# A change to a kernel

A Trainium2 kernel in raw Bass. Each change is traced through the code before it is run; then its result is given, and at the end why.

## The inputs

From the reference program:

~~~python
kernel_name = 'mk_conv_attn_hybrid_d4_conv_nchw96_c62a26'
~~~

The reference program's inputs, by name, type and shape:

~~~text
x: float32 [4, 96, 64, 64]
L0_conv_ln_g: float32 [2, 96]
L0_conv_ln_b: float32 [2, 96]
L0_conv_in_w: float32 [2, 96, 384]
L0_conv_conv_w: float32 [2, 192, 4]
L0_conv_conv_b: float32 [2, 192]
L0_conv_xproj_w: float32 [2, 192, 38]
L0_conv_dt_w: float32 [2, 6, 192]
L0_conv_dt_b: float32 [2, 192]
L0_conv_A_log: float32 [2, 192, 16]
L0_conv_Dp: float32 [2, 192]
L0_conv_out_w: float32 [2, 192, 96]
L0_conv_gp_w: float32 [96, 96]
L0_conv_gp_b: float32 [96]
L0_conv_fus_w: float32 [96, 192]
L0_conv_fus_b: float32 [96]
L0_conv_bn_g: float32 [96]
L0_conv_bn_b: float32 [96]
L1_conv_w3: float32 [96, 1, 3, 3]
L1_conv_b3: float32 [96]
L1_conv_w5: float32 [96, 1, 5, 5]
L1_conv_b5: float32 [96]
L1_conv_w7: float32 [96, 1, 7, 7]
L1_conv_b7: float32 [96]
L1_conv_wf: float32 [96, 288, 1, 1]
L1_conv_bf: float32 [96]
L2_attn_Wqkv: float32 [96, 288]
L2_attn_bqkv: float32 [288]
L2_attn_Wff: float32 [96, 96]
L2_attn_bff: float32 [96]
L2_ffn_W1: float32 [384, 96]
L2_ffn_b1: float32 [384]
L2_ffn_W2: float32 [96, 384]
L2_ffn_b2: float32 [96]
L3_attn_Wqkv: float32 [96, 288]
L3_attn_bqkv: float32 [288]
L3_attn_Wff: float32 [96, 96]
L3_attn_bff: float32 [96]
L3_ffn_W1: float32 [384, 96]
L3_ffn_b1: float32 [384]
L3_ffn_W2: float32 [96, 384]
L3_ffn_b2: float32 [96]
~~~

## The kernel

This version passes the check below. Parts that the changes do not touch are left out, as marked.

~~~python
import numpy as np
import concourse.bass as bass
from concourse import mybir
from contextlib import ExitStack
FP32 = mybir.dt.float32
FP16 = mybir.dt.float16
BF16 = mybir.dt.bfloat16
FP8 = mybir.dt.float8e5
ALU = mybir.AluOpType
ACT = mybir.ActivationFunctionType
AXIS = mybir.AxisListType
BATCH, C, SIDE = 4, 96, 64
TOKENS = SIDE * SIDE
DIN, STATES, TAPS, RANK = 2 * C, 16, 4, 6
CHUNK = 512
CHUNKS = TOKENS // CHUNK
GROUPS = 3
HALF = 64
STEP_UNITS = STATES * GROUPS
H_RING, P_RING, RING = 8, 8, 5
SAVED_AT_ONCE = 4
B_BANKS, Y_BANKS = 4, 2
SUM_LAG = 5
B_LEAD, DECAY_LEAD = 3, 4
POOL_UNITS, POOL_LEAD, B_RING = (19, 23, 27, 31, 35, 47), 4, 2
# ... lines 26 to 32 left out
C_FROM, DT_ROW = DT_AT + 2 * RANK, 2 * BC_ROWS
EPS = 1e-5
LN_EXP_SET = "natural_log_exp_and_others"
ORDER = []
# ... lines 37 to 66 left out
def due(slots, at):
    return [i for i, slot in enumerate(slots) if slot == at]
MEAN, VAR, OUT, X_FIRST, G2, Z_FIRST, PROJ, STEP, STEP2 = range(9)
def bank_uses():
    table, count = {}, [0, 0]
    for w in range(-1, STEPS + 1):
        norm, rest = [MEAN, VAR], [X_FIRST, G2, Z_FIRST, PROJ, STEP, STEP2]
# ... lines 74 to 97 left out
def b_landings(load):
    return sum(2 if POOL_UNITS[i % POOLED] >= 2 * STATES else 1 for i in range(load % B_RING, load + 1, B_RING))
# ... lines 100 to 107 stand in the diff
            @block.sync
            def _(sp):
                for tile, src in pairs:
                    sp.dma_start(tile, src).then_inc(loaded, 16)
                for tile, src, landed in ahead:
                    sp.dma_start(tile, src).then_inc(landed, 16)
                sp.wait_ge(loaded, 16 * len(pairs))
        nc.sync.sem_clear(loaded)
# ... lines 116 to 123 stand in the diff
        identity = sb("identity", [128, 128])
        mean_w = sb("mean_w", [C, C])
# ... lines 126 to 133 left out
        cols = sb("cols", [128, 2, GROUPS, 3])
# ... lines 135 to 164 left out
        prod = sb("prod", [128, P_RING, CHUNK])
        carry = sb("carry", [128, 4, STEP_UNITS])
        bpsum = ctx.enter_context(nc.psum_tensor("bpsum", [128, B_BANKS, CHUNK], FP32))
        ypsum = ctx.enter_context(nc.psum_tensor("ypsum", [128, Y_BANKS, CHUNK], FP32))
        mm = ctx.enter_context(nc.psum_tensor("mm", [128, 2, CHUNK], FP32))
# ... lines 170 to 178 left out
        (x0_loaded, x1_loaded, c0_loaded, c1_loaded, c2_loaded, c3_loaded, b0_loaded, b1_loaded, rows_ready, rows_stored, b_moved,
# ... lines 180 to 184 left out
         bands_clear, bands_set, bands_stored, bands_spread) = sems
        c_loaded = (c0_loaded, c1_loaded, c2_loaded, c3_loaded)
        b_loaded = (b0_loaded, b1_loaded)
        bank_full, bank_read = (bank0_full, bank1_full), (bank0_read, bank1_read)
        x_loaded, f_stored = (x0_loaded, x1_loaded), (f0_stored, f1_stored)
# ... lines 190 to 196 stand in the diff
            (w_x_raw[:, :, :], dram["w_x"]), (w_z[:, :, :], dram["w_z"]),
            (w_proj[:, :, :, 0:BC_ROWS], dram["w_proj"][:, :, :, 0:BC_ROWS]),
            (w_proj[:, :, :, BC_ROWS:DT_ROW], dram["w_proj"][:, :, :, C_FROM:C_FROM + BC_ROWS]),
            (w_proj[:, :, :, DT_ROW:], dram["w_proj"][:, :, :, DT_AT:DT_AT + 2 * RANK]),
# ... lines 201 to 205 left out
        with nc.semaphore("a_exp") as a_exp, nc.semaphore("picked") as picked, nc.semaphore("w_turned") as w_turned, \
                nc.semaphore("turned_copied") as turned_copied, nc.semaphore("w_folded") as w_folded:
            turned = decay[0:C, 0, 0:2 * 128].rearrange("p (k n) -> p k n", k=2)
            with nc.Block() as block:
# ... lines 210 to 232 left out
                def _(pe):
                    for part in range(2):
                        last = pe.transpose(mm[0:C, 0, 128 * part:128 * part + 128], w_out[:, 1, part, :], identity[:, :])
                    last.then_inc(w_turned, 1)
                    pe.wait_ge(turned_copied, 1)
                    for part in range(2):
                        last = pe.matmul(mm[:, 1, C * part:C * part + C], turned[:, part, :], w_fus[:, :], start=True, stop=True)
                    last.then_inc(w_folded, 1)
                @block.scalar
                def _(act):
                    act.activation(decay_rate[:, :, :, :], decay_rate[:, :, :, :], ACT.Exp).then_inc(a_exp, 1)
                    act.wait_ge(w_turned, 1)
# ... lines 245 to 256 stand in the diff
            nc.sync.sem_clear(picked)
# ... lines 258 to 264 left out
        def broadcast_rows(queue, kind, k, g, first, count, tile, loaded):
            for r0, r1, b in (((0, 128, 0),), ((0, 128, 1),), ((0, HALF, 0), (HALF, 128, 1)))[g]:
                rows = bc_dram[k % 2, kind, b, first:first + count, :].rearrange("s n -> (s n)")
                queue.dma_start(tile[r0:r1], rows.unsqueeze(0).to_broadcast([r1 - r0, count * CHUNK])).then_inc(loaded, 16)
# ... lines 269 to 274 left out
        with nc.Block() as block:
            @block.sync
            def _(sp):
                def load_x(pair, c):
                    sp.dma_start(x_in[pair][:, :, :],
                                 dram["x"][:, 2 * pair:2 * pair + 2, c * CHUNK:c * CHUNK + CHUNK]).then_inc(x_loaded[pair], 16)
# ... lines 281 to 297 left out
                def finish(w):
# ... lines 299 to 301 left out
                    if layer == 1:
                        sp.dma_start(f_dram[:, 2 * pair:2 * pair + 2, (c + 1) * CHUNK:(c + 2) * CHUNK],
# ... lines 304 to 314 stand in the diff
                    load_c(i)
                for w in range(STEPS):
                    for at in range(C_LOADS):
# ... lines 318 to 322 left out
                        if i < STEPS * C_LOADS:
# ... lines 324 to 334 stand in the diff
            def _(pe):
# ... lines 336 to 720 left out
        nc.all_engine_barrier(sem_only=True)
# ... lines 722 to 729 stand in the diff
SQUARE_AFTER, ROOT_AFTER = (5, 3), 5
CENTER_AFTER, VARIANCE_AFTER, SCALE_AFTER = 1, 4, 6
TILE = 128
TILES = TOKENS // TILE
HEADS = 6
HEAD = C // HEADS
HIDDEN = 4 * C
# ... lines 737 to 749 stand in the diff
        wk = sb("wk", [C + 1, 2, C])
        wv = sb("wv", [C + 1, 2, C])
        wff = sb("wff", [C, 2, C])
        bff = sb("bff", [C + 1, 2, C])
        head_mask = sb("head_mask", [C, C])
        w1 = sb("w1", [C, 2, HIDDEN], FP8)
        w2 = sb("w2", [128, 2, THIRDS, C], FP8)
        b1 = sb("b1", [128, 2, THIRDS])
        b2 = sb("b2", [128, 2, 4, C])
# ... lines 759 to 764 stand in the diff
            group_mean = tmp("group_mean", [C, C])
            eps = tmp("eps2", [128, 1])
            scale0 = tmp("scale0", [C, 1])
            shift0 = tmp("shift0", [C, BATCH])
            gp_wt = tmp("gp_wt", [C, C])
            fus2 = tmp("fus2", [C, C])
            gpt = tmp("gpt", [C, 40])
# ... lines 772 to 812 stand in the diff
            const = gpt[:, 20:24]
            shifted = gpt[:, 24:28]
# ... lines 815 to 863 stand in the diff
                        pe.wait_ge(mean_ready, b + 1)
                        pe.matmul(tp[0:C, 0, 480 + b:481 + b], group_mean[:, :], small[:, b, 0:1],
                                  start=True, stop=True).then_inc(pre_mm, 1)
# ... lines 867 to 911 stand in the diff
                                   saturate=False)
                    act.activation(b8[:, 2 * THIRDS:].rearrange("p (l j n) -> p l j n", l=2, j=4), b2[:, :, :, :], ACT.Copy,
                                   saturate=False).then_inc(dev_cast, 1)
# ... lines 915 to 933 stand in the diff
                    def chain(ins):
                        count[0] += 1
# ... lines 936 to 948 stand in the diff
                            return small[:, b, i:i + 1]
                        dve.wait_ge(pre_mm, 2 * b + 1)
                        dve.wait_ge(mean_ready, b + 1)
                        chain(dve.tensor_copy(at(2), mean))
# ... lines 953 to 958 stand in the diff
                        chain(dve.reciprocal(at(6), at(5)))
                        chain(dve.tensor_tensor(at(7), at(2), at(6), ALU.mult))
                        dve.tensor_scalar(at(7), at(7), -1.0, None, ALU.mult).then_inc(gn_ready, 1)
                    for b in range(BATCH):
                        dve.bn_aggr(x_mean[:, b, :], x_stats[:, b, 0:CHUNKS, :].rearrange("p c k -> p (c k)"))
                        last = dve.bn_aggr(f_mean[:, b, :], f_stats[:, b, 1:, :].rearrange("p c k -> p (c k)"))
# ... lines 965 to 970 stand in the diff
                    chain(dve.tensor_tensor(shifted, f_mean[:, :, 0], const, ALU.add))
                    chain(dve.tensor_reduce(mu, shifted, AXIS.X, ALU.add))
                    chain(dve.tensor_scalar(mu, mu, 1.0 / BATCH, None, ALU.mult))
                    chain(dve.tensor_scalar(shifted, shifted, mu, None, ALU.subtract))
                    chain(dve.tensor_tensor(shifted, shifted, shifted, ALU.mult))
                    chain(dve.tensor_tensor(shifted, shifted, f_mean[:, :, 1], ALU.add))
                    chain(dve.tensor_reduce(var, shifted, AXIS.X, ALU.add))
                    dve.tensor_scalar(var, var, 1.0 / BATCH, EPS, ALU.mult, ALU.add).then_inc(var_ready, 1)
                    dve.wait_ge(root_ready, 1)
# ... lines 980 to 1004 stand in the diff
        dev = sb("dev_t", [128, TILES, C])
        haug = sb("haug", [128, 2, TILES, C + 1])
        h_t = sb("h_t", [C + 1, TOKENS])
# ... lines 1008 to 1013 left out
        out_rows = sb("out_rows", [C, 2, CHUNK])
# ... lines 1015 to 1018 left out
        handles = [ctx.enter_context(nc.semaphore(n)) for n in names]
# ... lines 1020 to 1022 left out
        group_loaded = (group0_loaded, group1_loaded, group2_loaded, group3_loaded)
        out_stored = (out0_stored, out1_stored)
# ... lines 1025 to 1037 left out
        for p in range(PHASES + 1):
# ... lines 1039 to 1050 left out
                fills[MLP_O, p, CHUNKS - 1] = len(fills)
            else:
# ... lines 1053 to 1058 stand in the diff
                def load_group(i):
# ... lines 1060 to 1076 stand in the diff
            def _(pe):
                def fuse(i):
                    if i >= 2:
# ... lines 1080 to 1088 stand in the diff
                    pe.wait_ge(x1_ready, i + 1)
                    for k in range(GROUP_TOKENS // TILE):
                        half, j = divmod(k, 4)
                        last = pe.transpose(convp[:, i % 2, half, j * C:j * C + C], x1[:, i % 2, k * TILE:(k + 1) * TILE],
                                            ident[0:C, 0:C])
                    last.then_inc(rows_full, 1)
                def turn(p, c, kind, rows):
# ... lines 1096 to 1098 left out
                    for j in range(4):
                        last = pe.transpose(tp[0:rows, fill % 2, j * TILE:(j + 1) * TILE], haug[:, p % 2, 4 * c + j, 0:rows],
# ... lines 1101 to 1274 left out
            def _(dve):
                count = [0]
                def chain(ins):
                    count[0] += 1
                    ins.then_inc(dve_step, 1)
                    dve.wait_ge(dve_step, count[0])
                def center(v):
# ... lines 1282 to 1291 left out
                    dve.tensor_tensor(dev[:, :, :], src, stat[:, 0, :].unsqueeze(2).to_broadcast([128, TILES, C]),
                                      ALU.subtract).then_inc(ln_centered, 1)
                def variance(v):
                    dve.wait_ge(ln_squared, v + 1)
                    chain(dve.tensor_reduce(stat[:, 1, :], haug[:, v % 2, :, 0:C], AXIS.X, ALU.add))
                    dve.tensor_scalar(stat[:, 1, :], stat[:, 1, :], 1.0 / C, LN_EPS, ALU.mult, ALU.add).then_inc(ln_var, 1)
                def scale(v):
                    dve.wait_ge(ln_root, v + 1)
                    chain(dve.reciprocal(stat[:, 2, :], stat[:, 2, :]))
                    dve.tensor_tensor(haug[:, v % 2, :, 0:C], dev[:, :, :], stat[:, 2, :].unsqueeze(2).to_broadcast([128, TILES, C]),
                                      ALU.mult).then_inc(ln_ready, 1)
                def add_input(i):
                    dve.wait_ge(conv_full, i + 1)
# ... lines 1305 to 1312 stand in the diff
                        center(p + 1)
                    for i in due(FUSE_PHASE, p):
                        add_input(2 * CONV_GROUPS + i)
# ... lines 1316 to 1318 left out
                    dve.tensor_copy(gram[:, 0, :], mp[0:C + 1, 0, 0:C + 1]).then_inc(gram_step, 1)
                    dve.wait_ge(small_mm, 4 * n + 1)
                    dve.tensor_copy(gram[:, 1, 0:C], mp[0:C + 1, 1, 0:C]).then_inc(gram_step, 1)
                    dve.wait_ge(small_mm, 4 * n + 2)
                    dve.tensor_tensor(gram[0:C, 2, 0:C], mp[0:C, 0, 0:C], head_mask[:, :], ALU.mult).then_inc(gram_step, 1)
# ... lines 1324 to 1329 left out
                    src = residual_of(p)
# ... lines 1331 to 1410 left out
        for g, parts in enumerate(spans):
# ... lines 1412 to 1430 left out
    for g, parts in enumerate(spans):
# ... lines 1432 to 1456 left out
def hybrid_kernel(nc, dram, out):
    f_dram = nc.dram_tensor("fused_map", (C, BATCH, CHUNK + TOKENS), FP32, kind="Internal").ap()
    x0_dram = nc.dram_tensor("x0_biased_map", (C, BATCH, TOKENS), FP32, kind="Internal").ap()
    with nc.sbuf_tensor("x_stats", [C, BATCH, CHUNKS + 1, 6], FP32) as x_stats, \
            nc.sbuf_tensor("f_stats", [C, BATCH, CHUNKS + 1, 6], FP32) as f_stats:
# ... lines 1462 to 1468 left out
    dram = {k[3:]: nc.dram_tensor(k, a.shape, mybir.dt.from_np(a.dtype), kind="ExternalInput").ap()
            for k, a in arrays.items()}
# ... lines 1471 to 1474 left out
~~~

## The check

Each version is built for the chip and then run in the instruction-level simulator with its race detector on. The run must end, and the outputs must be finite and agree with the reference within bounds. A version can fail by a data race, a semaphore race, a deadlock, NaN or inf, wrong values, a read of memory that it has not written, or a refusal by the build. The simulator fills memory that was never written with NaN and refuses most reads of bytes that still belong to an earlier tile. The race detector takes semaphore waits and drains, with what follows from them, as order. Queue order serves between TensorE's matmuls and transposes, except in the row-tile case below; on another engine it does not order a compute instruction's write after an earlier compute instruction's read, whatever the distance. It also counts as data races, when nothing orders them, two engines on one PSUM bank and 32-partition quadrant, reads included; two matmuls from different row tiles of one tiling mode into one bank and quadrant; and two Pool instructions in which different Q7 cores both read or both write the same 16 partitions, the cores being counted from each operand's start partition. A wait on an engine's compute instruction covers its earlier compute instructions. Most reads of SBUF or PSUM bytes last written under another tensor's name are refused, padding included.

## Change 1, to the kernel above

~~~diff
--- before.py
+++ after.py
@@ -100,8 +100,12 @@
 def c_landings(load):
     return sum(2 if i % C_LOADS >= 2 * C_LOADS // GROUPS else 1 for i in range(load % C_RING, load + 1, C_RING))
 SIDES = (3, 5, 7)
-TAP_AT, TAPS_ALL = (0, 3, 8), 15
-SPREAD_AT = (9, 13)
+ROW_BLOCKS, BLOCK_ROWS, EDGE = 4, 16, 3
+PATCH_ROWS, HALF_SIDE = BLOCK_ROWS + 2 * EDGE, SIDE // 2
+HALF_ROW = HALF_SIDE + EDGE
+PATCH, PATCH_OUT = 4 * PATCH_ROWS, 2 * BLOCK_ROWS * len(SIDES)
+TAP_ROWS, TAP_COLS = PATCH_ROWS + BLOCK_ROWS - 1, 9
+SPREAD_AT = 9
 def load_all(nc, pairs, ahead):
     with nc.semaphore("setup_loaded") as loaded:
         with nc.Block() as block:
@@ -116,8 +120,8 @@
         nc.all_engine_barrier(sem_only=True)
 def mamba_phase(nc, dram, f_dram, x_stats, f_stats):
     bc_dram = nc.dram_tensor("bc_map", (2, 2, 2, STATES, CHUNK), FP32, kind="Internal").ap()
-    tap_dram = nc.dram_tensor("tap_bands", (C, 2 * SIDE, TAPS_ALL), FP32, kind="Internal").ap()
-    dram["band_rows"] = nc.dram_tensor("band_rows", (C, SIDE, SIDE, TAPS_ALL), FP32, kind="Internal").ap()
+    tap_dram = nc.dram_tensor("tap_map", (C, TAP_COLS, TAP_ROWS * len(SIDES)), FP32, kind="Internal").ap()
+    dram["patch_rows"] = nc.dram_tensor("patch_rows", (PATCH, C, 2, PATCH_OUT), FP32, kind="Internal").ap()
     with ExitStack() as ctx:
         def sb(name, shape, dtype=FP32):
             return ctx.enter_context(nc.sbuf_tensor(name, shape, dtype))
@@ -190,7 +194,8 @@
         spare = states[0:C, :, :].rearrange("p r n -> p (r n)")
         conv_rows = spare[:, 0:2 * TAPS * DIN].rearrange("p (l k n) -> p l k n", l=2, k=TAPS)
         w_x_raw = spare[:, 2 * TAPS * DIN:2 * TAPS * DIN + 2 * DIN].rearrange("p (l n) -> p l n", l=2)
-        bands = prod[0:C, 0:4, :].rearrange("p r n -> p (r n)")[:, 0:2 * SIDE * TAPS_ALL].rearrange("p (q j) -> p q j", j=TAPS_ALL)
+        taps = prod[0:C, 0:2, :].rearrange("p r n -> p (r n)")[:, 0:TAP_COLS * TAP_ROWS * len(SIDES)] \
+            .rearrange("p (q r k) -> p q r k", q=TAP_COLS, k=len(SIDES))
         dw_taps = zpre[0:C, 0, 0:sum(side * side for side in SIDES)]
         load_all(nc, [
             (dw_taps, dram["dw"]), (identity[:, :], dram["identity"]), (mean_w[:, :], dram["mean_w"]),
@@ -245,12 +250,13 @@
                     act.activation(turned, mm[0:C, 0, 0:2 * 128].rearrange("p (k n) -> p k n", k=2), ACT.Copy).then_inc(turned_copied, 1)
                 @block.gpsimd
                 def _(pool):
-                    pool.memset(bands, 0.0).then_inc(bands_clear, 1)
+                    pool.memset(taps, 0.0).then_inc(bands_clear, 1)
                     pool.wait_ge(bands_clear, 1)
                     first = 0
                     for k, side in enumerate(SIDES):
                         for ky in range(side):
-                            pool.tensor_copy(bands[:, SIDE - 1 + side // 2 - ky, TAP_AT[k]:TAP_AT[k] + side],
+                            left = EDGE + 1 - side // 2
+                            pool.tensor_copy(taps[:, left:left + side, TAP_ROWS - 1 - BLOCK_ROWS - EDGE + 1 + side // 2 - ky, k],
                                              dw_taps[:, first:first + side]).then_inc(bands_set, 1)
                             first += side
             nc.sync.sem_clear(a_exp)
@@ -304,11 +310,16 @@
                                      fused[pair][:, :, :]).then_inc(f_stored[pair], 16)
                     elif c + 1 < CHUNKS:
                         load_x(pair, c + 1)
-                def spread_bands(row):
-                    sp.dma_start(dram["band_rows"][:, row, :, :].rearrange("c m j -> c (m j)"),
-                                 tap_dram[:, SIDE - 1 - row:2 * SIDE - 1 - row, :].rearrange("c m j -> c (m j)")).then_inc(bands_spread, 16)
+                def spread_taps(i):
+                    q, co = divmod(i, 2)
+                    t, at = divmod(q, 4)
+                    width, kinds = BLOCK_ROWS * len(SIDES), len(SIDES)
+                    window = bass.AP(tap_dram.tensor, ((q + 1 - co) * TAP_ROWS + PATCH_ROWS - 1) * kinds,
+                                     [[TAP_COLS * TAP_ROWS * kinds, C], [-kinds, PATCH_ROWS], [1, width]])
+                    sp.dma_start(dram["patch_rows"][PATCH_ROWS * at:PATCH_ROWS * (at + 1), :, t, width * co:width * (co + 1)]
+                                 .rearrange("r c m -> c r m"), window).then_inc(bands_spread, 16)
                 sp.wait_ge(bands_set, sum(SIDES))
-                sp.dma_start(tap_dram.rearrange("c q j -> c (q j)"), bands.rearrange("c q j -> c (q j)")).then_inc(bands_stored, 16)
+                sp.dma_start(tap_dram.rearrange("c q j -> c (q j)"), taps.rearrange("c q r k -> c (q r k)")).then_inc(bands_stored, 16)
                 store_rows(0)
                 move_b(0)
                 for i in range(C_RING):
@@ -324,11 +335,11 @@
                             load_c(i)
                         if at == SP_AT and w >= 1:
                             finish(w)
-                        for i in due(SPREAD_AT, at):
+                        if at == SPREAD_AT and w < 16:
                             sp.wait_ge(bands_stored, 16)
-                            spread_bands(2 * w + i)
+                            spread_taps(w)
                 finish(STEPS)
-                sp.wait_ge(bands_spread, 16 * SIDE)
+                sp.wait_ge(bands_spread, 16 * 16)
                 for pair in range(2):
                     sp.wait_ge(f_stored[pair], 16 * CHUNKS)
             @block.tensor
@@ -722,8 +733,9 @@
 CONV_GROUPS = 4
 GROUP_ROWS = SIDE // CONV_GROUPS
 GROUP_TOKENS = TOKENS // CONV_GROUPS
-PAIRS = C // 2
-W_RING, I_RING, O_RING, G_RING = 3, 4, 3, 4
+W_CHANNELS, IMAGE_SIZE = 4, 2 * PATCH_ROWS * BATCH * ROW_BLOCKS * HALF_ROW
+X0_STORE_AT = (12, 32, 52, 72)
+W_RING, I_RING, O_RING, G_RING = 3, 4, 4, 4
 PHASES = 4 * BATCH
 OUT_PHASE = (8, 9, 16, 16)
 FUSE_PHASE = (1, 2, 3, 4, 4, 5, 6, 7)
@@ -737,13 +749,14 @@
 THIRDS = HIDDEN // 128
 GN_EPS, LN_EPS = 1e-5, 1e-5
 def batch_phase(nc, dram, f_dram, x0_dram, x_stats, f_stats, out):
-    img_dram = nc.dram_tensor("normed_map", (C, SIDE, BATCH, SIDE), FP32, kind="Internal").ap()
-    dw_dram = nc.dram_tensor("depthwise_map", (C, SIDE, BATCH, 3, SIDE), FP32, kind="Internal").ap()
+    img_dram = nc.dram_tensor("normed_map", (C * IMAGE_SIZE + 1,), FP32, kind="Internal").ap()
+    img_of = img_dram[0:C * IMAGE_SIZE].rearrange("(c f r b n) -> c f r b n", c=C, f=2, r=PATCH_ROWS, b=BATCH)
+    dw_dram = nc.dram_tensor("depthwise_map", (C, BATCH, PATCH_OUT, ROW_BLOCKS * HALF_SIDE), FP32, kind="Internal").ap()
     with ExitStack() as ctx:
         def sb(name, shape, dtype=FP32):
             return ctx.enter_context(nc.sbuf_tensor(name, shape, dtype))
         ident = sb("ident", [128, 128])
-        vecs = sb("vecs", [C, 9])
+        vecs = sb("vecs", [C, 8 + BATCH])
         GP_B, FUS_B, BN_G, BN_B, BF, B3, B5, B7, CONV_B = range(9)
         wf = sb("wf", [C, 3, C])
         wq_t = sb("wq_t", [C, 2, C + 1])
@@ -759,6 +772,7 @@
         convp = ctx.enter_context(nc.psum_tensor("convp", [128, 2, 2, CHUNK], FP32))
         tp = ctx.enter_context(nc.psum_tensor("tp", [128, 2, CHUNK], FP32))
         mp = ctx.enter_context(nc.psum_tensor("mp", [128, 2, CHUNK], FP32))
+        banks = convp[:, :, :, :].rearrange("p i h n -> p (i h) n")
         with ExitStack() as prep:
             def tmp(name, shape, dtype=FP32):
                 return prep.enter_context(nc.sbuf_tensor(name, shape, dtype))
@@ -772,41 +786,41 @@
             w1_32 = tmp("w1_32", [C, 2, HIDDEN])
             w2_32 = tmp("w2_32", [128, 2, THIRDS, C])
             b8 = tmp("b8", [128, 2 * THIRDS + 2 * 4 * C], FP8)
-            x0 = tmp("x0", [C, 2, TOKENS])
-            work = tmp("work", [C, 2, TOKENS])
+            x0 = tmp("x0", [C, BATCH, TOKENS])
+            fmap = tmp("fmap", [C, 2, TOKENS])
+            padded = tmp("padded", [C, 2, 2, PATCH_ROWS, ROW_BLOCKS, HALF_ROW])
             xb_stats = tmp("xb_stats", [C, BATCH, CHUNKS, 6])
             small = tmp("small", [C, BATCH, 8])
-            bands = tmp("band_w", [128, W_RING, 128, TAPS_ALL])
-            image = tmp("image", [128, I_RING, BATCH, SIDE])
-            sums = tmp("dw_sums", [128, O_RING, BATCH, 3, SIDE])
+            patch_w = tmp("patch_w", [PATCH, W_RING, W_CHANNELS, 2, PATCH_OUT])
+            image = tmp("image", [PATCH, I_RING, BATCH * ROW_BLOCKS, HALF_ROW])
+            sums = tmp("dw_sums", [PATCH_OUT, O_RING, BATCH, ROW_BLOCKS * HALF_SIDE])
             names = ["dve_step", "sums_ready", "gp_full", "gp_ready", "const_full", "var_ready", "root_ready", "bias_full",
-                     "dev_cast", "const_ready", "fx0_loaded", "fx1_loaded", "f_scaled", "x0_added", "x0_stored", "img_stored",
-                     "mean_ready", "square_ready", "pre_mm", "gn_var", "gn_root", "gn_ready", "norm_ready",
-                     "bands0_loaded", "bands1_loaded", "bands2_loaded", "zeroed",
+                     "dev_cast", "const_ready", "first_loaded", "rest_loaded", "fx0_loaded", "fx1_loaded", "fx2_loaded", "fx3_loaded",
+                     "x0_added", "x0_stored", "img0_stored", "img1_stored",
+                     "mean_ready", "square_ready", "pre_mm", "gn_var", "gn_root", "gn_ready", "norm_ready", "zeroed",
+                     "patch0_loaded", "patch1_loaded", "patch2_loaded",
                      "image0_loaded", "image1_loaded", "image2_loaded", "image3_loaded",
-                     "conv_done", "evicted", "sums0_stored", "sums1_stored", "sums2_stored"]
+                     "conv_done", "evicted", "sums0_stored", "sums1_stored", "sums2_stored", "sums3_stored"]
             handles = [prep.enter_context(nc.semaphore(n)) for n in names]
             (dve_step, sums_ready, gp_full, gp_ready, const_full, var_ready, root_ready, bias_full,
-             dev_cast, const_ready, fx0_loaded, fx1_loaded, f_scaled, x0_added, x0_stored, img_stored,
-             mean_ready, square_ready, pre_mm, gn_var, gn_root, gn_ready, norm_ready,
-             bands0_loaded, bands1_loaded, bands2_loaded, zeroed,
+             dev_cast, const_ready, first_loaded, rest_loaded, fx0_loaded, fx1_loaded, fx2_loaded, fx3_loaded,
+             x0_added, x0_stored, img0_stored, img1_stored,
+             mean_ready, square_ready, pre_mm, gn_var, gn_root, gn_ready, norm_ready, zeroed,
+             patch0_loaded, patch1_loaded, patch2_loaded,
              image0_loaded, image1_loaded, image2_loaded, image3_loaded,
-             conv_done, evicted, sums0_stored, sums1_stored, sums2_stored) = handles
-            fx_loaded = (fx0_loaded, fx1_loaded)
-            bands_loaded = (bands0_loaded, bands1_loaded, bands2_loaded)
+             conv_done, evicted, sums0_stored, sums1_stored, sums2_stored, sums3_stored) = handles
+            img_stored = (img0_stored, img1_stored)
+            fx_loaded = (fx0_loaded, fx1_loaded, fx2_loaded, fx3_loaded)
+            patch_loaded = (patch0_loaded, patch1_loaded, patch2_loaded)
             image_loaded = (image0_loaded, image1_loaded, image2_loaded, image3_loaded)
-            sums_stored = (sums0_stored, sums1_stored, sums2_stored)
-            def fx_of(b):
-                return [(work[:, b % 2, :], f_dram[:, b, CHUNK:], fx_loaded[b % 2]),
-                        (x0[:, b % 2, :], dram["x"][:, b, 0:TOKENS], fx_loaded[b % 2])]
-            load_all(nc, [
-                (ident[:, :], dram["identity"]), (vecs[:, 0:8], dram["vecs"]), (group_mean[:, :], dram["group_mean"]),
-                (wf[:, :, :], dram["wf_t"]), (gp_wt[:, :], dram["gp_wt"]), (fus2[:, :], dram["w_fus2"]),
-                (wq_t[:, :, :], dram["wq_t"]), (wk[:, :, :], dram["wk"]), (wv[:, :, :], dram["wv"]),
-                (wff[:, :, :], dram["wff"]), (bff[:, :, :], dram["bff"]),
-                (head_mask[:, :], dram["head_mask"]), (w1_32[:, :, :], dram["w1"]), (w2_32[:, :, :, :], dram["w2"]),
-                (b1[:, :, :], dram["b1"]), (b2[:, :, :, :], dram["b2"]),
-            ], fx_of(0) + fx_of(1))
+            sums_stored = (sums0_stored, sums1_stored, sums2_stored, sums3_stored)
+            first = [(gp_wt[:, :], dram["gp_wt"]), (vecs[:, 0:8], dram["vecs"]), (fus2[:, :], dram["w_fus2"]),
+                     (group_mean[:, :], dram["group_mean"])]
+            rest = [(ident[:, :], dram["identity"]), (wf[:, :, :], dram["wf_t"]),
+                    (wq_t[:, :, :], dram["wq_t"]), (wk[:, :, :], dram["wk"]), (wv[:, :, :], dram["wv"]),
+                    (wff[:, :, :], dram["wff"]), (bff[:, :, :], dram["bff"]),
+                    (head_mask[:, :], dram["head_mask"]), (w1_32[:, :, :], dram["w1"]), (w2_32[:, :, :, :], dram["w2"]),
+                    (b1[:, :, :], dram["b1"]), (b2[:, :, :, :], dram["b2"])]
             x_mean = gpt[:, 0:8].rearrange("p (b k) -> p b k", b=BATCH)
             f_mean = gpt[:, 8:16].rearrange("p (b k) -> p b k", b=BATCH)
             gp = gpt[:, 16:20]
@@ -815,49 +829,65 @@
             mu = gpt[:, 32:33]
             var = gpt[:, 33:34]
             root = gpt[:, 34:35]
+            conv_b = gpt[:, 35:36]
             with nc.Block() as block:
                 @block.sync
                 def _(sp):
-                    def load_bands(p):
-                        if p >= W_RING:
-                            sp.wait_ge(conv_done, p - W_RING + 1)
-                        for a in range(2):
-                            half = slice(SIDE * a, SIDE * a + SIDE)
-                            sp.dma_start(bands[half, p % W_RING, half, :].rearrange("h m j -> h (m j)"),
-                                         dram["band_rows"][2 * p + a, :, :, :].rearrange("h m j -> h (m j)")).then_inc(bands_loaded[p % W_RING], 16)
-                    def load_image(p):
-                        if p >= I_RING:
-                            sp.wait_ge(conv_done, p - I_RING + 1)
-                        sp.dma_start(image[:, p % I_RING, :, :].rearrange("p b w -> p (b w)"),
-                                     img_dram[2 * p:2 * p + 2, :, :, :].rearrange("c h b w -> (c h) (b w)")).then_inc(image_loaded[p % I_RING], 16)
-                    for p in range(W_RING):
-                        load_bands(p)
+                    def load_patches(j):
+                        if j >= W_RING:
+                            sp.wait_ge(conv_done, W_CHANNELS * (j - W_RING + 1))
+                        sp.dma_start(patch_w[:, j % W_RING, :, :, :].rearrange("p c t m -> p (c t m)"),
+                                     dram["patch_rows"][:, W_CHANNELS * j:W_CHANNELS * (j + 1), :, :]
+                                     .rearrange("p c t m -> p (c t m)")).then_inc(patch_loaded[j % W_RING], 16)
+                    def load_image(c):
+                        if c >= I_RING:
+                            sp.wait_ge(conv_done, c - I_RING + 1)
+                        for e in range(2):
+                            flat = slice(c * IMAGE_SIZE + e, (c + 1) * IMAGE_SIZE + e)
+                            sp.dma_start(image[2 * PATCH_ROWS * e:2 * PATCH_ROWS * (e + 1), c % I_RING, :, :].rearrange("p n i -> p (n i)"),
+                                         img_dram[flat].rearrange("(r n) -> r n", r=2 * PATCH_ROWS)).then_inc(image_loaded[c % I_RING], 16)
+                    for tile, src in first:
+                        sp.dma_start(tile, src).then_inc(first_loaded, 16)
+                    def load_f(b):
+                        sp.dma_start(fmap[:, b % 2, :], f_dram[:, b, CHUNK:]).then_inc(fx_loaded[b], 16)
+                    def load_x(b):
+                        sp.dma_start(x0[:, b, :], dram["x"][:, b, 0:TOKENS]).then_inc(fx_loaded[b], 16)
+                    load_f(0)
+                    load_x(0)
+                    load_f(1)
+                    load_x(1)
+                    load_x(2)
+                    for b in range(2, BATCH):
+                        sp.wait_ge(x0_added, b - 1)
+                        load_f(b)
+                        if b + 1 < BATCH:
+                            load_x(b + 1)
+                    for tile, src in rest:
+                        sp.dma_start(tile, src).then_inc(rest_loaded, 16)
+                    for j in range(W_RING):
+                        load_patches(j)
                     for b in range(BATCH):
-                        sp.wait_ge(x0_added, b + 1)
-                        sp.dma_start(x0_dram[:, b, :], x0[:, b % 2, :]).then_inc(x0_stored, 16)
-                        sp.wait_ge(norm_ready, b + 1)
-                        sp.dma_start(img_dram[:, :, b, :], work[:, b % 2, :].rearrange("c (h w) -> c h w", w=SIDE)).then_inc(img_stored, 16)
-                        if b + 2 < BATCH:
-                            sp.wait_ge(x0_stored, 16 * (b + 1))
-                            sp.wait_ge(img_stored, 16 * (b + 1))
-                            for tile, src, landed in fx_of(b + 2):
-                                sp.dma_start(tile, src).then_inc(landed, 16)
-                    sp.wait_ge(img_stored, 16 * BATCH)
-                    for p in range(I_RING):
-                        load_image(p)
-                    for p in range(PAIRS):
-                        if p + W_RING < PAIRS:
-                            load_bands(p + W_RING)
-                        if p + I_RING < PAIRS:
-                            load_image(p + I_RING)
+                        for phase in range(2):
+                            sp.wait_ge(norm_ready, 2 * b + phase + 1)
+                            sp.dma_start(img_of[:, phase, :, b, :],
+                                         padded[:, b % 2, phase, :, :, :].rearrange("c r n i -> c r (n i)")).then_inc(img_stored[b % 2], 16)
+                    for i in range(2):
+                        sp.wait_ge(img_stored[i], 32 * BATCH // 2)
+                    for c in range(I_RING):
+                        load_image(c)
+                    for c in range(C):
+                        if c % W_CHANNELS == W_CHANNELS - 1 and c // W_CHANNELS + W_RING < C // W_CHANNELS:
+                            load_patches(c // W_CHANNELS + W_RING)
+                        if c + I_RING < C:
+                            load_image(c + I_RING)
+                        for b in due(X0_STORE_AT, c):
+                            sp.dma_start(x0_dram[:, b, :], x0[:, b, :]).then_inc(x0_stored, 16)
                     sp.wait_ge(x0_stored, 16 * BATCH)
                 @block.tensor
                 def _(pe):
+                    pe.wait_ge(first_loaded, 16 * len(first))
                     pe.wait_ge(sums_ready, 1)
                     pe.matmul(tp[0:C, 1, 0:4], gp_wt[:, :], x_mean[:, :, 0], start=True, stop=True).then_inc(gp_full, 1)
-                    for k, col in enumerate((B3, B5, B7)):
-                        last = pe.matmul(tp[0:C, 0, 0:1], wf[:, k, :], vecs[:, col:col + 1], start=k == 0, stop=k == 2)
-                    last.then_inc(bias_full, 1)
                     pe.wait_ge(gp_ready, 1)
                     pe.matmul(mp[0:C, 1, 0:4], fus2[:, :], gp, start=True, stop=True).then_inc(const_full, 1)
                     for b in range(BATCH):
@@ -867,45 +897,48 @@
                         pe.wait_ge(square_ready, b + 1)
                         pe.matmul(mp[0:C, 1, 480 + b:481 + b], group_mean[:, :], small[:, b, 1:2],
                                   start=True, stop=True).then_inc(pre_mm, 1)
-                    pe.wait_ge(zeroed, 1)
-                    for p in range(PAIRS):
-                        pe.wait_ge(bands_loaded[p % W_RING], 32 * (p // W_RING + 1))
-                        pe.wait_ge(image_loaded[p % I_RING], 16 * (p // I_RING + 1))
-                        if p >= 2:
-                            pe.wait_ge(evicted, p - 1)
-                        flat = convp[:, p % 2, :, :].rearrange("p e n -> p (e n)")
-                        for k, side in enumerate(SIDES):
-                            pad = side // 2
-                            into = flat[:, k * BATCH * SIDE:(k + 1) * BATCH * SIDE].rearrange("p (b w) -> p b w", b=BATCH)
-                            for i, kx in enumerate([pad] + [kx for kx in range(side) if kx != pad]):
-                                left, right = max(0, pad - kx), min(SIDE, SIDE + pad - kx)
-                                last = pe.matmul(into[:, :, left:right], bands[:, p % W_RING, :, TAP_AT[k] + kx],
-                                                 image[:, p % I_RING, :, left + kx - pad:right + kx - pad],
-                                                 start=i == 0, stop=i == side - 1)
+                    pe.wait_ge(rest_loaded, 16 * len(rest))
+                    for k, col in enumerate((B3, B5, B7)):
+                        last = pe.matmul(mp[0:C, 0, 0:1], wf[:, k, :], vecs[:, col:col + 1], start=k == 0, stop=k == 2)
+                    last.then_inc(bias_full, 1)
+                    for c in range(C):
+                        j = c // W_CHANNELS
+                        pe.wait_ge(patch_loaded[j % W_RING], 16 * (j // W_RING + 1))
+                        pe.wait_ge(image_loaded[c % I_RING], 32 * (c // I_RING + 1))
+                        if c >= 4:
+                            pe.wait_ge(evicted, c - 3)
+                        for t in range(2):
+                            last = pe.matmul(banks[0:PATCH_OUT, c % 4, :].rearrange("m (n i) -> m n i", i=HALF_SIDE),
+                                             patch_w[:, j % W_RING, c % W_CHANNELS, t, :],
+                                             image[:, c % I_RING, :, 2 * t:2 * t + HALF_SIDE], start=t == 0, stop=t == 1)
                         last.then_inc(conv_done, 1)
                 @block.scalar
                 def _(act):
-                    def scale_fused(b):
-                        act.wait_ge(fx_loaded[b % 2], 32 * (b // 2 + 1))
-                        act.activation(work[:, b % 2, :], work[:, b % 2, :], ACT.Identity, scale=scale0[:, :],
-                                       bias=shift0[:, b:b + 1]).then_inc(f_scaled, 1)
                     def normalise(b):
                         act.wait_ge(gn_var, b + 1)
                         act.activation(small[:, b, 5:6], small[:, b, 4:5], ACT.Sqrt).then_inc(gn_root, 1)
                         act.wait_ge(gn_ready, b + 1)
-                        act.activation(work[:, b % 2, :], x0[:, b % 2, :], ACT.Identity, scale=small[:, b, 6:7],
-                                       bias=small[:, b, 7:8]).then_inc(norm_ready, 1)
+                        act.wait_ge(zeroed, 1)
+                        if b >= 2:
+                            act.wait_ge(img_stored[b % 2], 32 * (b // 2))
+                        rows = x0[:, b, :].rearrange("c (n r w) -> c r n w", n=ROW_BLOCKS, w=SIDE)
+                        scale, bias = small[:, b, 6:7], small[:, b, 7:8]
+                        for phase in range(2):
+                            cols = slice(1 - phase, SIDE, 2)
+                            into = padded[:, b % 2, phase, :, :, 2 - phase:2 - phase + HALF_SIDE]
+                            act.activation(into[:, EDGE:EDGE + BLOCK_ROWS, :, :], rows[:, :, :, cols], ACT.Identity, scale=scale, bias=bias)
+                            act.activation(into[:, 0:EDGE, 1:, :], rows[:, BLOCK_ROWS - EDGE:, :ROW_BLOCKS - 1, cols], ACT.Identity,
+                                           scale=scale, bias=bias)
+                            act.activation(into[:, EDGE + BLOCK_ROWS:, :ROW_BLOCKS - 1, :], rows[:, 0:EDGE, 1:, cols], ACT.Identity,
+                                           scale=scale, bias=bias).then_inc(norm_ready, 1)
+                    act.wait_ge(first_loaded, 16 * len(first))
                     act.wait_ge(gp_full, 1)
                     act.activation(gp, tp[0:C, 1, 0:4], ACT.Relu, bias=vecs[:, GP_B:GP_B + 1]).then_inc(gp_ready, 1)
                     act.wait_ge(var_ready, 1)
                     act.activation(root, var, ACT.Sqrt).then_inc(root_ready, 1)
-                    act.wait_ge(const_ready, 1)
-                    scale_fused(0)
-                    scale_fused(1)
                     for b in range(BATCH):
                         normalise(b)
-                        if b + 2 < BATCH:
-                            scale_fused(b + 2)
+                    act.wait_ge(rest_loaded, 16 * len(rest))
                     act.activation(w1[:, :, :], w1_32[:, :, :], ACT.Copy, saturate=False)
                     act.activation(w2[:, :, :, :], w2_32[:, :, :, :], ACT.Copy, saturate=False)
                     act.activation(b8[:, 0:2 * THIRDS].rearrange("p (l k) -> p l k", l=2), b1[:, :, :], ACT.Copy,
@@ -915,19 +948,17 @@
                     act.wait_ge(dev_cast, 1)
                     act.activation(b1[:, :, :], b8[:, 0:2 * THIRDS].rearrange("p (l k) -> p l k", l=2), ACT.Copy)
                     act.activation(b2[:, :, :, :], b8[:, 2 * THIRDS:].rearrange("p (l j n) -> p l j n", l=2, j=4), ACT.Copy)
-                    for p in range(PAIRS):
-                        act.wait_ge(conv_done, p + 1)
-                        if p >= O_RING:
-                            act.wait_ge(sums_stored[p % O_RING], 16 * (p // O_RING))
-                        flat = convp[:, p % 2, :, :].rearrange("p e n -> p (e n)")
-                        act.activation(sums[:, p % O_RING, :, :, :],
-                                       flat[:, 0:3 * BATCH * SIDE].rearrange("p (k b w) -> p b k w", k=3, b=BATCH),
+                    for c in range(C):
+                        act.wait_ge(conv_done, c + 1)
+                        if c >= O_RING:
+                            act.wait_ge(sums_stored[c % O_RING], 16 * (c // O_RING))
+                        act.activation(sums[:, c % O_RING, :, :], banks[0:PATCH_OUT, c % 4, :].rearrange("m (b n) -> m b n", b=BATCH),
                                        ACT.Copy).then_inc(evicted, 1)
-                        act.wait_ge(evicted, p + 1)
-                        act.dma_start(dw_dram[2 * p:2 * p + 2, :, :, :, :].rearrange("c h b k w -> (c h) (b k w)"),
-                                      sums[:, p % O_RING, :, :, :].rearrange("p b k w -> p (b k w)")).then_inc(sums_stored[p % O_RING], 16)
+                        act.wait_ge(evicted, c + 1)
+                        act.dma_start(dw_dram[c, :, :, :].rearrange("b m n -> m b n"),
+                                      sums[:, c % O_RING, :, :]).then_inc(sums_stored[c % O_RING], 16)
                     for i in range(O_RING):
-                        act.wait_ge(sums_stored[i], 16 * (PAIRS // O_RING))
+                        act.wait_ge(sums_stored[i], 16 * (C // O_RING))
                 @block.vector
                 def _(dve):
                     count = [0]
@@ -936,13 +967,15 @@
                         ins.then_inc(dve_step, 1)
                         dve.wait_ge(dve_step, count[0])
                     def add_residual(b):
-                        dve.wait_ge(f_scaled, b + 1)
-                        dve.tensor_tensor(x0[:, b % 2, :], x0[:, b % 2, :], work[:, b % 2, :], ALU.add).then_inc(x0_added, 1)
+                        dve.wait_ge(fx_loaded[b], 32)
+                        dve.scalar_tensor_tensor(x0[:, b, :], fmap[:, b % 2, :], scale0[:, :], x0[:, b, :],
+                                                 ALU.mult, ALU.add).then_inc(x0_added, 1)
                         dve.wait_ge(x0_added, b + 1)
                         for c in range(CHUNKS):
-                            last = dve.bn_stats(xb_stats[:, b, c, :], x0[:, b % 2, c * CHUNK:(c + 1) * CHUNK])
+                            last = dve.bn_stats(xb_stats[:, b, c, :], x0[:, b, c * CHUNK:(c + 1) * CHUNK])
                         chain(last)
-                        dve.bn_aggr(small[:, b, 0:2], xb_stats[:, b, :, :].rearrange("p c k -> p (c k)")).then_inc(mean_ready, 1)
+                        chain(dve.bn_aggr(small[:, b, 0:2], xb_stats[:, b, :, :].rearrange("p c k -> p (c k)")))
+                        dve.tensor_tensor(small[:, b, 0:1], small[:, b, 0:1], shift0[:, b:b + 1], ALU.add).then_inc(mean_ready, 1)
                     def group_norm(b):
                         mean, mean_sq = tp[0:C, 0, 480 + b:481 + b], mp[0:C, 1, 480 + b:481 + b]
                         def at(i):
@@ -953,6 +986,7 @@
                         chain(dve.tensor_tensor(at(3), at(0), at(2), ALU.subtract))
                         chain(dve.tensor_tensor(at(3), at(3), at(3), ALU.mult))
                         dve.tensor_tensor(at(1), at(1), at(3), ALU.add).then_inc(square_ready, 1)
+                        chain(dve.tensor_tensor(at(2), at(2), shift0[:, b:b + 1], ALU.subtract))
                         dve.wait_ge(pre_mm, 2 * b + 2)
                         dve.tensor_scalar(at(4), mean_sq, GN_EPS, None, ALU.add).then_inc(gn_var, 1)
                         dve.wait_ge(gn_root, b + 1)
@@ -965,6 +999,7 @@
                     last.then_inc(sums_ready, 1)
                     dve.memset(eps[:, :], GN_EPS)
                     dve.wait_ge(sums_ready, 1)
+                    dve.wait_ge(first_loaded, 16 * len(first))
                     dve.wait_ge(gp_ready, 1)
                     dve.wait_ge(const_full, 1)
                     chain(dve.tensor_scalar(const, mp[0:C, 1, 0:4], vecs[:, FUS_B:FUS_B + 1], None, ALU.add))
@@ -980,25 +1015,23 @@
                     chain(dve.reciprocal(scale0[:, :], root))
                     chain(dve.tensor_tensor(scale0[:, :], scale0[:, :], vecs[:, BN_G:BN_G + 1], ALU.mult))
                     chain(dve.tensor_scalar(const, const, mu, None, ALU.subtract))
+                    dve.tensor_scalar(shift0[:, :], const, scale0[:, :], vecs[:, BN_B:BN_B + 1], ALU.mult, ALU.add).then_inc(const_ready, 1)
+                    dve.wait_ge(const_ready, 1)
+                    for b in range(BATCH):
+                        add_residual(b)
+                        group_norm(b)
                     dve.wait_ge(bias_full, 1)
-                    dve.tensor_tensor(vecs[:, CONV_B:CONV_B + 1], tp[0:C, 0, 0:1], vecs[:, BF:BF + 1], ALU.add)
-                    dve.tensor_scalar(shift0[:, :], const, scale0[:, :], vecs[:, BN_B:BN_B + 1], ALU.mult, ALU.add).then_inc(const_ready, 1)
-                    add_residual(0)
-                    for b in range(BATCH):
-                        if b == 0:
-                            add_residual(1)
-                        group_norm(b)
-                        if 2 <= b + 1 < BATCH:
-                            add_residual(b + 1)
+                    chain(dve.tensor_tensor(conv_b, mp[0:C, 0, 0:1], vecs[:, BF:BF + 1], ALU.add))
+                    dve.tensor_scalar(vecs[:, CONV_B:CONV_B + BATCH], shift0[:, :], conv_b, None, ALU.add)
                 @block.gpsimd
                 def _(pool):
-                    for a in range(2):
-                        last = pool.memset(bands[SIDE * a:SIDE * a + SIDE, :, SIDE - SIDE * a:2 * SIDE - SIDE * a, :], 0.0)
+                    for i in range(2):
+                        last = pool.memset(padded[:, i, :, :, :, :].rearrange("c f r n i -> c (f r n i)"), 0.0)
                     last.then_inc(zeroed, 1)
             nc.sync.sem_clear(range(handles[0].num, handles[-1].num + 1))
             nc.all_engine_barrier(sem_only=True)
         x0_group = sb("x0_group", [C, G_RING, GROUP_TOKENS])
-        parts = sb("dw_parts", [C, G_RING, GROUP_ROWS, 3, SIDE])
+        parts = sb("dw_parts", [C, G_RING, 2, ROW_BLOCKS, 3, ROW_BLOCKS * HALF_SIDE])
         x1 = sb("x1", [C, 2, GROUP_TOKENS])
         t_next = sb("t_next", [128, 2, TILES, C])
         t = sb("t", [128, 2, TILES, C])
@@ -1053,6 +1086,8 @@
                 for kind in (ATT_T, ATT_O):
                     for c in range(CHUNKS):
                         fills[kind, p, c] = len(fills)
+        def rows_of(tensor, b, row, count):
+            return tensor[:, b, :].rearrange("c (n r w) -> c n (r w)", n=ROW_BLOCKS, w=SIDE)[:, :, row * SIDE:(row + count) * SIDE]
         with nc.Block() as block:
             @block.sync
             def _(sp):
@@ -1060,17 +1095,21 @@
                     b, g = divmod(i, CONV_GROUPS)
                     if i >= G_RING:
                         sp.wait_ge(x1_ready, i - G_RING + 1)
-                    r = slice(g * GROUP_ROWS, (g + 1) * GROUP_ROWS)
-                    sp.dma_start(parts[:, i % G_RING, :, :, :].rearrange("c h k w -> c h (k w)"),
-                                 dw_dram[:, r, b, :, :].rearrange("c h k w -> c h (k w)")).then_inc(group_loaded[i % G_RING], 16)
-                    sp.dma_start(x0_group[:, i % G_RING, :],
-                                 x0_dram[:, b, g * GROUP_TOKENS:(g + 1) * GROUP_TOKENS]).then_inc(group_loaded[i % G_RING], 16)
+                    width = ROW_BLOCKS * 3
+                    sp.dma_start(parts[:, i % G_RING, :, :, :, :].rearrange("c o j k n -> c o (j k n)"),
+                                 dw_dram[:, b, :, :].rearrange("c (o j) n -> c o j n", o=2)[:, :, width * g:width * (g + 1), :]
+                                 .rearrange("c o j n -> c o (j n)")).then_inc(group_loaded[i % G_RING], 16)
+                    sp.dma_start(x0_group[:, i % G_RING, :].rearrange("c (n w) -> c n w", n=ROW_BLOCKS),
+                                 rows_of(x0_dram, b, 4 * g, 4)).then_inc(group_loaded[i % G_RING], 16)
                 for i in range(BATCH * CONV_GROUPS):
                     load_group(i)
                 for b in range(BATCH):
                     for c in range(CHUNKS):
                         sp.wait_ge(t_taken, fills[OUT_T, b, c] + 1)
-                        sp.dma_start(out[b, :, c * CHUNK:(c + 1) * CHUNK], out_rows[:, c % 2, :]).then_inc(out_stored[c % 2], 16)
+                        g, half = divmod(c, 2)
+                        blocks = rows_of(out.rearrange("b c n -> c b n"), b, 4 * g, 4)
+                        sp.dma_start(blocks[:, 2 * half:2 * half + 2, :],
+                                     out_rows[:, c % 2, :].rearrange("c (n w) -> c n w", n=2)).then_inc(out_stored[c % 2], 16)
                 for i in range(2):
                     sp.wait_ge(out_stored[i], 16 * BATCH * CHUNKS // 2)
             @block.tensor
@@ -1080,9 +1119,9 @@
                         pe.wait_ge(rows_taken, i - 1)
                     pe.wait_ge(group_loaded[i % G_RING], 32 * (i // G_RING + 1))
                     for half in range(2):
-                        r = slice(half * (GROUP_ROWS // 2), (half + 1) * (GROUP_ROWS // 2))
                         for k in range(3):
-                            last = pe.matmul(convp[0:C, i % 2, half, :], wf[:, k, :], parts[:, i % G_RING, r, k, :],
+                            last = pe.matmul(convp[0:C, i % 2, half, :], wf[:, k, :],
+                                             parts[:, i % G_RING, half, :, k, :].rearrange("c j (n i) -> c n j i", n=ROW_BLOCKS),
                                              start=k == 0, stop=k == 2)
                     last.then_inc(conv_full, 1)
                 def turn_rows(i):
@@ -1305,8 +1344,14 @@
                     dve.wait_ge(group_loaded[i % G_RING], 32 * (i // G_RING + 1))
                     if i >= 2:
                         dve.wait_ge(rows_full, i - 1)
-                    dve.scalar_tensor_tensor(x1[:, i % 2, :], convp[0:C, i % 2, :, :].rearrange("c h n -> c (h n)"),
-                                             vecs[:, CONV_B:CONV_B + 1], x0_group[:, i % G_RING, :], ALU.add, ALU.add).then_inc(x1_ready, 1)
+                    bias = CONV_B + i // CONV_GROUPS
+                    for half in range(2):
+                        cols = slice(1 - half, SIDE, 2)
+                        last = dve.scalar_tensor_tensor(
+                            x1[:, i % 2, :].rearrange("c (n w) -> c n w", w=SIDE)[:, :, cols],
+                            convp[0:C, i % 2, half, :].rearrange("c (n w) -> c n w", w=HALF_SIDE), vecs[:, bias:bias + 1],
+                            x0_group[:, i % G_RING, :].rearrange("c (n w) -> c n w", w=SIDE)[:, :, cols], ALU.add, ALU.add)
+                    last.then_inc(x1_ready, 1)
                 def attention(p):
                     n, (b, layer, _) = nth(p), phase_of(p)
                     if p + 1 < PHASES:
~~~

### Trace

1. The diff in order.
   - Constants: four row blocks of 16 rows, a 3-row edge, PATCH_ROWS 22, HALF_ROW 35, PATCH 88, PATCH_OUT 96, TAP_ROWS 37, TAP_COLS 9.
   - Mamba phase: `taps` replaces `bands` in `prod`; `tap_map` and `patch_rows` in DRAM; 16 spread DMAs instead of 64.
   - Batch phase: flat `img_dram` with one extra element, `dw_dram` by channel, `vecs` to 12 columns, and `padded`, `fmap`, `patch_w`, `image`, `sums` with new semaphores.
   - SP, PE, ACT, DVE and Pool bodies of the preparation block are rewritten.
   - The second block: `parts`, `rows_of`, output order, fuse matmuls, and `add_input` in two halves.

2. `taps`: 9*37*3 = 999 floats, within the 1024 of `prod[0:C, 0:2, :]`. Pool makes 3+5+7 = 15 copies, equal to `sum(SIDES)`. Columns: `left = 4 - side//2`, so side 7 fills 1..7, side 3 fills 3..5. Row is 18 + pad - ky, for side 7 from 21 down to 15. All are in range. The waits guarding later uses of `prod` are in left-out lines.

3. `spread_taps(i)`: q = i//2, co = i%2. Offset is ((q+1-co)*37 + 21)*3, steps 999, -3, 1. Patch row r and output row j read tap row 21-r+j, from 0 to 36; column from 0 (q=0, co=1) to 8 (q=7, co=0). Matching 21-r+j = 18+pad-ky gives ky = r-3-j+pad, the right vertical correlation. Sixteen DMAs give 256, equal to `16 * 16`. The old version spread two rows per w for 64 rows, so at least 32 steps exist.

4. Horizontally, the tap column q+1-co equals left+kx = 4-pad+kx. Hence kx-pad = q-3-co: output phase co uses an input at offset q-3-co from its own column. This must later agree with where phase co is written.

5. SBUF of the preparation: `x0` 65536, `fmap` 32768, `padded` 49280, `patch_w` 9216, `image` 8960, `sums` 8192, together 173952 bytes. The remaining printed tensors come to about 20.5 KB, so roughly 190 KiB; the Trainium skill's SBUF page gives about 208 KiB usable. It fits.

6. Loads. `load_f(2)` waits `x0_added >= 1`, the last reader of fmap slot 0; `load_f(3)` waits 2. All four x0 slots are separate. Each `fx_loaded[b]` receives one f and one x, 32, and DVE waits 32. No partial count is used. `x0_store` follows all `norm_ready` waits on SP, which follow the adds through `gn_ready`.

7. `padded`: ACT waits `zeroed` and, for b=2, `img_stored[0] >= 32`, both phase stores of b=0. Each phase increments `norm_ready` on the third activation, which covers the two before it. End waits: 32*4//2 = 64 per slot, matching four stores of 16.

8. Image loads: 44*560 = 24640 = IMAGE_SIZE per e, offset by e. Does channel 95, e=1 read element C*IMAGE_SIZE, which nothing writes? Yes; it lands in partition 87, last column, i=34. The matmul reads columns `2 * t:2 * t + HALF_SIDE`, at most 33, so that NaN is copied but never computed on. Elsewhere the shifted i=34 holds a neighbour row's first value, also unused. A DMA of the single unwritten DRAM element remains a small risk of refusal.

9. Convolution ring. c=0..3 use four banks; c=4 waits `evicted >= 1`; c=95 waits 92. Patch slot j=3 is loaded after `conv_done >= 4`; image c=4 after 1. Moving size is 16*32 = 512 columns, one bank. Output uses 96 partitions, contraction 88. Per `sums` slot, 24 stores of 16 match `C // O_RING`. `gn` statistics: mean has the shift added, then at(2) subtracts it again before at(7), so the bias is right for unshifted x0. The bias matmul moved to mp bank 0, which no other instruction of this block uses except DVE's read of the result behind `bias_full`. No collision appears.

10. The end of DVE: `vecs[:, CONV_B:CONV_B + BATCH]` is written without an increment, before the block ends. Whether the block's end drains is not printed; a possible risk only.

11. Which input column does the matmul stream? In `normalise`, phase 0 takes odd columns and starts at position 2: position i holds column 2i-3. Phase 1 takes even columns from position 1: position i holds 2i-2. Image partitions are at = 2e+f, q = 4t+2e+f, and position is 2t+n+e. For f=0: 2n+4t+2e-3 = 2n+q-3. For f=1: 2n+4t+2e-2 = 2n+q-3. Both agree: input column is 2n+q-3.

12. With step 4, the output column is input minus (q-3-co) = 2n+co. So co=0 produces even columns and co=1 odd ones. Check with side 3, co=0, n=0: kx = q-2, so q=3 is the centre tap and its input column is 0. The output is column 0, even.

13. Which columns receive co=0? `dw_dram` row m = 48*co + 3*j + k. `"c (o j) n -> c o j n"` with o=2 makes o = co, so `parts[:, slot, half, ...]` is phase co = half, and `convp[0:C, i % 2, half, :]` holds it. Row order (block, row, i) matches `x0_group` from `rows_of`. Then `add_input` uses `cols = slice(1 - half, SIDE, 2)`: half 0 goes to columns 1, 3, 5, ..., half 1 to 0, 2, 4.

14. Could another line swap the phases back? The matmul puts `patch_w` columns on partitions in order, the eviction copies `0:PATCH_OUT` straight, the store keeps m, and `x0_group` is loaded in natural column order. The output DMA writes natural columns too. Nothing restores them: the convolution result of column 0 is added to x0 of column 1, and the reverse, for every pair.

15. Remaining second block: `parts` is 49152 bytes as before; `load_group` still gives 32 per slot; `rows_full` and `rows_taken` ordering is kept; 1 + 1 DVE halves with the increment on the second cover the first. Output chunk c = 2g+half writes blocks 2half, 2half+1, rows 4g..4g+3, consistent with the token order.

16. Forecast: the phase swap is certain on every schedule and gives finite but misplaced convolution output, one pixel off within each pair. The unwritten element of step 8 and the unmarked last write of step 10 are only possible faults. Wrong values are the expected failure.

Verdict before the run: it gives wrong values (chance of passing: 8 in 100).

### Result

The version produced NaN or inf.

~~~text
NonfiniteError: normed_map has 1 nan elements, 0.004058441558441558%
~~~

## Trying a fix

Steps 8 and 13 found both faults. The message's 1 NaN in 24640 elements is IMAGE_SIZE: channel 95's `e = 1` load reads never-written element C*IMAGE_SIZE of normed_map. That element needs a defined value, and `1 - half` in `add_input` must become `half`.

~~~diff
--- before.py
+++ after.py
@@ -874,4 +874,7 @@
                     for i in range(2):
                         sp.wait_ge(img_stored[i], 32 * BATCH // 2)
+                    sp.dma_start(img_dram[C * IMAGE_SIZE:C * IMAGE_SIZE + 1].unsqueeze(0),
+                                 padded[0:1, 0, 0, 0, 0, 0:1]).then_inc(img_stored[1], 16)
+                    sp.wait_ge(img_stored[1], 32 * BATCH // 2 + 16)
                     for c in range(I_RING):
                         load_image(c)
@@ -1347,5 +1350,5 @@
                     bias = CONV_B + i // CONV_GROUPS
                     for half in range(2):
-                        cols = slice(1 - half, SIDE, 2)
+                        cols = slice(half, SIDE, 2)
                         last = dve.scalar_tensor_tensor(
                             x1[:, i % 2, :].rearrange("c (n w) -> c n w", w=SIDE)[:, :, cols],
~~~

The copied element is a border zero: phase 0 writes positions from 2, so position 0 keeps the memset value. SP has passed all `norm_ready` waits, and the new wait for 80 precedes every image load; no other wait counts this increment. Half 0 now lands on even columns. No space is added. Remaining risks are the one-element access form, the unmarked last write of `vecs` and faults in left-out lines. Chance of passing: 80 in 100.

The patched version passed the check.

The run confirms that the two hunks together pass the check; neither was run alone, so the `cols` hunk rests on the recount, and the patched version was not run on a chip. The border zero defines the spare element; by the code this hunk meets the check and changes no result, since no matmul reads that element. The `cols` hunk is the one that changes what a chip would compute. It gives up little: one more DMA and one more wait before the first image load. Each row of the `e = 1` load could instead have stopped one element short, since no matmul reads the last one.

## Why change 1 failed

The decisive rule comes from the check: memory that was never written holds NaN, and a DMA that reads it is refused whether or not an engine computes on it. Before the change each image load read whole channels without an offset, all of them stored, and the matmul slices made the horizontal shift.

The matmul never takes the stray value, which lands in the image's last column. By the code, a chip would copy a word inside the allocation and never compute on it, so only the checker objects to this fault.

The second fault has its own rule: a phase must be written back to the columns it was computed for. The old `add_input` worked on whole rows, so it had no phase to misplace.

The trace in hindsight. Step 8 found the exact element, channel 95, e = 1, partition 87, i = 34, and correctly saw that no matmul reads it. It then called the DMA only "a small risk of refusal", as if a NaN mattered only once an engine computes on it. Step 16 kept that as "only possible", and so the verdict named wrong values where the run ended at the refused read. The load is unconditional, and the check names both the NaN fill and reads of unwritten memory. The failure was thus certain on every schedule and came before any output comparison.

Steps 11 to 14, the phase swap, hold on recount, and the patched version mends it. Its effect in the failing version was never seen, because the refused read ended the run first.

Step 10's unmarked last `vecs` write is outside the repair, and the patched version passed with it. The byte sums of step 5 recount correctly.

To carry over. When a flat DRAM tensor is read through a window shifted by one element, compare the last element read with the last element stored. Under this check a DMA that carries one unwritten element fails, even if no engine computes on it.
